# A change to a kernel

A Trainium2 kernel in raw Bass. Each change is traced through the code before it is run; then its result is given, and at the end why.

## The inputs

From the reference program:

~~~python
kernel_name = 'mk_decoder_postln_d1_seqx_r8_ee6d6b'
~~~

The reference program's inputs, by name, type and shape:

~~~text
x: float32 [2, 512, 128]
ctx_1024: float32 [2, 154, 128]
L0_attn_Wq: float32 [128, 128]
L0_attn_Wk: float32 [128, 128]
L0_attn_Wv: float32 [128, 128]
L0_attn_Wf: float32 [128, 16]
L0_attn_Wbet: float32 [128, 16]
L0_attn_Wo: float32 [128, 128]
L0_attn_delta: float32 [16]
L0_attn_lamb_params: float32 [128]
L0_attn_norm_weight: float32 [128]
L0_attn_gate_w1: float32 [128, 8]
L0_attn_gate_w2: float32 [8, 128]
L0_xattn_Wq: float32 [128, 128]
L0_xattn_bq: float32 [128]
L0_xattn_Wk: float32 [128, 128]
L0_xattn_bk: float32 [128]
L0_xattn_Wv: float32 [128, 128]
L0_xattn_bv: float32 [128]
L0_xattn_Wo: float32 [128, 128]
L0_xattn_bo: float32 [128]
L0_ffn_keys: float32 [16, 128]
L0_ffn_w1: float32 [16, 512, 128]
L0_ffn_b1: float32 [16, 512]
L0_ffn_w2: float32 [16, 128, 512]
L0_ffn_b2: float32 [16, 128]
L0_ffn_rw: float32 [16, 128]
L0_ffn_rb: float32 [16]
~~~

## The kernel

This version passes the check below. Parts that the changes do not touch are left out, as marked.

~~~python
from contextlib import ExitStack
import concourse.bass as bass
from concourse import mybir
F32 = mybir.dt.float32
F32R = mybir.dt.float32r
U32 = mybir.dt.uint32
ALU = mybir.AluOpType
ACT = mybir.ActivationFunctionType
AX = mybir.AxisListType
P = 128
B, S, D = 2, 512, 128
H, DH = 16, 8
TB = S // P
G = TB * H
NK = DH // 2 + 1
NR = NK + DH
NM = 2 * NK - 2
C = 154
CR = C - P
NQ = H // 4
# ... lines 21 to 29 left out
def bc(ap, axis, n):
    v = ap.unsqueeze(axis)
    shape = list(v.shape)
    shape[axis] = n
    return v.broadcast_to(tuple(shape))
def decoder_layer(nc, xTok, xT, ctxT, wqkv, wsmall, gw2, wo, cols, rowsb, xw, keysrw, b2, w1T, w2T, b1T, consts, out):
    ctx = ExitStack()
    with ctx:
        def sb(name, shape, dt=F32):
            return ctx.enter_context(nc.sbuf_tensor(name, shape, dt))
        def sem(name):
            return ctx.enter_context(nc.semaphore(name))
        def f(ap):
            return ap.bitcast(F32)
        PS = ctx.enter_context(nc.psum_tensor("PS", [P, 8, 512], F32))
        epst = sb("epst", [P, 2])
        x_sb = sb("x_sb", [P, B, TB, D])
        xT_sb = sb("xT_sb", [P, B, S])
        ctxT_sb = sb("ctxT_sb", [P, B, C])
        wqkv_sb = sb("wqkv_sb", [P, 3, D])
        wsmall_sb = sb("wsmall_sb", [P, 2 * H + DH])
        gw2_sb = sb("gw2_sb", [DH, D])
        wo_sb = sb("wo_sb", [P, D])
        cols_sb = sb("cols_sb", [P, 4 + 2 * NQ])
# ... lines 54 to 57 left out
        const_sb = sb("const_sb", [P, 3 * P + 2 * 2 * H + NQ * 4 + E])
        delta_col, normw_col, lowneg_col = (cols_sb[:, i:i + 1] for i in range(3))
        lamb_col = cols_sb[:, 3 + 2 * NQ:]
# ... lines 61 to 65 left out
        sel = const_sb[:, 3 * P:3 * P + 4 * H].rearrange("p (k n) -> p k n", k=2)
        hmask = const_sb[:, 3 * P + 4 * H:3 * P + 4 * H + NQ * 4].rearrange("p (q a) -> p q a", q=NQ)
        iota = const_sb[:, 3 * P + 4 * H + NQ * 4:]
        wq = wqkv_sb[:, 0, :]
        gw1 = wsmall_sb[:, 2 * H:2 * H + DH]
# ... lines 71 to 82 left out
        KS = sb("KS", [P, B, NQ, 4, C], F32R)
        Kr = sb("Kr", [P, B, NQ, 4, 32], F32R)
        Vm = sb("Vm", [P, B, H, 32])
        Vr = sb("Vr", [P, B, NQ, 4, 32])
# ... lines 87 to 90 left out
        fgt = sb("fgt", [P, S])
        gateT = sb("gateT", [P, B, S])
        kc = sb("kc", [P, S])
        qinv = sb("qinv", [P, B, G])
        Akk = sb("Akk", [P, DH, S])
# ... lines 96 to 104 stand in the diff
        orr = sb("orr", [P, S])
        attn = osq
        res = sb("res", [P, TB, D])
        stats = sb("stats", [P, TB, 6])
        mv = sb("mv", [P, TB, 2])
# ... lines 110 to 112 left out
        x1T = xsol
# ... lines 114 to 116 left out
        prob = [Pt[:, r, :] for r in range(4)] + [og[:], osq[:], orr[:], xsol[:]]
        Osb = sb("Osb", [P, NQ, S])
        rden = sb("rden", [P, TB * H])
        On = osq[:].rearrange("p (t k) -> p t k", k=DH)
        OnT = orr
        x2 = sb("x2", [P, B, TB, D])
        acc = x2
        x2H = sb("x2H", [P, B, S], F32R)
        x2L = sb("x2L", [P, B, S], F32R)
# ... lines 126 to 133 left out
        gates = sb("gates", [P, B * TB, E])
        gatesT = xsol[0:E, :]
# ... lines 136 to 143 left out
        kx = scratch[:, 0:NQ * B * C].rearrange("p (q n) -> p q n", q=NQ)
        vx = scratch[:, NQ * B * C:NQ * B * C + 2 * B * D].rearrange("p (k b n) -> p k b n", k=2, b=B)
        kE = scratch[:, 4 * S - E:]
        scratch = Osb[:].rearrange("p q s -> p (q s)")
        kxS = scratch[:, 0:NQ * B * C].bitcast(F32R).rearrange("p (q n) -> p q n", q=NQ)
        ctxR = scratch[:, NQ * B * C:NQ * B * C + B * 4 * 32].rearrange("p (b a n) -> p b a n", b=B, a=4)
# ... lines 150 to 162 stand in the diff
        ld_b1 = [sem(f"ld_b1_{i}") for i in range(2)]
        wh_ready = [sem(f"wh_ready_{i}") for i in range(2)]
        block = ctx.enter_context(nc.Block())
        N_X, N_FIRST, N_ATTN, N_LATE = 2, 5, 11, 6
        FRONT = (["k", "q", "ksum", "zb", "zf", ("rep", 0), ("rep", 1), "gh", ("rep", 2), ("rep", 3), ("rep", 4), "g2",
# ... lines 168 to 171 left out
        KEPT = 4
        FIRST_BANKS = {"k": 4, "q": 6, "ksum": 0, "zb": 1, "zf": 2, "gh": 5, "g2": 5, "qT": 7, "qss": 4}
        def front_bank(b, item):
            if isinstance(item, tuple):
                kind, n = item
# ... lines 177 to 183 stand in the diff
            return (sq, qsq, beta, kinv)[n - KEPT - 5]
        def score_bank(b, i):
            return (6, 7, 0)[i % 3] if b == 0 else 6 + i % 2
        STATES = [(0, 0)] + [(d, wrapped) for d in range(1, NK - 1) for wrapped in (0, 1)] + [(NK - 1, 0)]
        def state_copy(m):
            d, wrapped = STATES[m]
            i0, i1 = (DH - d, DH) if wrapped else (0, min(DH - d, d if d == NK - 1 else DH))
            first = d if not wrapped else (DH - d)
            entries = M[:].rearrange("p i j g -> p (i j) g")[:, first:first + (i1 - i0 - 1) * (DH + 2) + 1:DH + 2, :]
            return d, entries, i0, i1
        def state_read(b, d):
            return NM * b + max(m for m in range(NM) if STATES[m][0] == d) + 1
        def front_read(item, b):
            if isinstance(item, tuple):
                kind, n = item
                if kind == "rep" and b and n >= KEPT:
                    return "rep_sb", n - KEPT + 1
                return ("rep_used", NR * b + n + 1) if kind == "rep" else ("m_ready", state_read(b, n))
            return {"q": "qcp_ready", "qT": "qsq_ready", "qss": "qinv_ready", "k": "kcp_ready", "zb": "beta_ready",
                    "zf": "f_ready", "ksum": "kinv_ready", "gh": "ghc_ready", "g2": "gate_ready"}[item], b + 1
# ... lines 204 to 226 left out
        def _(sp):
            for n, (dst, src) in enumerate((
                    (wqkv_sb[:], wqkv), (xT_sb[:, 0], xT[:, 0]), (wsmall_sb[:], wsmall), (cols_sb[:], cols),
# ... lines 230 to 240 left out
            def second_weights(k, e, done, gelus):
                sp.wait_ge(s["gelu_ready"], gelus)
                sp.dma_start(b1_sb[:, k, :], of(b1T, e, "n")).then_inc(ld_b1[k], 16)
                sp.wait_ge(s["y_ready"], done)
# ... lines 245 to 249 left out
            sp.wait_ge(s["rep_sb"], NK - KEPT)
# ... lines 251 to 255 left out
            sp.wait_ge(s["rep_sb"], NR - KEPT)
# ... lines 257 to 269 left out
            for b in range(B):
                sp.wait_ge(s["fin_ready"], TB * (b + 1))
                sp.dma_start(out[:, b], fin[:, b]).then_inc(s["out_done"], 16)
            sp.wait_ge(s["out_done"], 16 * B)
        @block.tensor
        def _(pe):
# ... lines 276 to 278 left out
            def keep_warm(bank, n):
                for _ in range(n):
                    mm(PS[:, bank, :], ident, xT_sb[:, 0, :], start=True, stop=True)
            def front(b, item):
                n = FRONT[b].index(item)
                bank = front_bank(b, item)
                before = [x for x in FRONT[b][:n] if front_bank(b, x) == bank]
# ... lines 286 to 288 left out
                elif b:
                    name, value = front_read([x for x in FRONT[b - 1] if front_bank(b - 1, x) == bank][-1], b - 1)
# ... lines 291 to 293 left out
                if item == "q":
# ... lines 295 to 297 left out
                elif item == "qT":
                    inc(mm(o, wq, xt, start=True, stop=True), "qt_ready")
                elif item == "qss":
                    pe.wait_ge(s["qsq_ready"], b + 1)
                    for t in range(TB):
                        last = mm(o[:, t * H:(t + 1) * H], qsq[:, t * P:(t + 1) * P], sel[:, 0, 0:H],
                                  start=True, stop=True)
                    inc(last, "qss_ready")
                elif item == "k":
                    inc(mm(o, wqkv_sb[:, 1, :], xt, start=True, stop=True), "k_ready")
                elif item == "zb":
                    inc(mm(o, wfb[:, 1, :], xt, start=True, stop=True), "zb_ready")
                elif item == "zf":
                    inc(mm(o, wfb[:, 0, :], xt, start=True, stop=True), "zf_ready")
                elif item == "ksum":
                    pe.wait_ge(s["ksq_ready"], b + 1)
                    inc(mm(o, headones, sq, start=True, stop=True), "ksum_ready")
                elif item == "gh":
                    inc(mm(o[0:DH, :], gw1, xt, start=True, stop=True), "gh_ready")
                elif item == "g2":
                    pe.wait_ge(s["ghc_ready"], b + 1)
                    inc(mm(o, gw2_sb[:], gateh, start=True, stop=True), "g2_ready")
                elif item[0] == "rep":
                    n = item[1]
                    if (b, n) == (0, NK):
                        pe.wait_ge(s["wrepv_ready"], 1)
                    inc(mm(o, wrep[:, 0, n, :] if n < NK else wrep[:, 1, n - NK, :], xt, start=True, stop=True),
                        "rep_ready")
                else:
                    d = item[1]
                    if d == 0:
                        pe.wait_ge(s["kd_ready"], b + 1)
                    else:
                        pe.wait_ge(s["kk_ready"], NK * b + d + 1)
                    for t in range(TB):
                        last = nc.tensor.transpose(o[:, t * P:(t + 1) * P], Akk[:, d, t * P:(t + 1) * P], ident)
                    inc(last, "tr_ready")
# ... lines 335 to 340 stand in the diff
                for n in ns:
                    j = OUT_ORDER[n]
                    pe.wait_ge(s["okv_ready"], DH * b + n + 1)
                    inc(mm(PS[32 * (j // 2):32 * (j // 2) + 32, 5, :], sel[:, j % 2, :], Akv[:, j, :],
                           start=(j % 2 == 0), stop=(j % 2 == 1), tile_position=(0, 32 * (j // 2)),
                           skip_group_check=True), "oT_ready")
# ... lines 347 to 365 left out
            def score_maxima(b, ns):
                for n in ns:
# ... lines 368 to 372 left out
                    for k in range(2):
                        last = mm(PS[:, 4 + 2 * (n % 2) + k, 0:2 * C], QS[0:96, qd, t * P:(t + 1) * P],
# ... lines 375 to 402 left out
            def cross_step(b, i):
# ... lines 404 to 408 left out
                elif st == 4:
# ... lines 410 to 417 left out
            def norm_transposes(b):
                pe.wait_ge(s["on_ready"], b + 1)
                for t in range(TB):
                    last = nc.tensor.transpose(
                        PS[:, 4, t * P:(t + 1) * P],
                        On[:, t * H:(t + 1) * H, :].rearrange("p h k -> p (h k)"), ident)
# ... lines 424 to 443 left out
            def gate_transposes(b):
                pe.wait_ge(s["g_ready"], b + 1)
                for t in range(TB):
                    last = nc.tensor.transpose(PS[0:E, 4, t * P:(t + 1) * P], gates[:, b * TB + t, :], ident)
                inc(last, "gT_ready")
            def bias_rows(b):
                pe.wait_ge(s["gT_sb"], b + 1)
                pe.wait_ge(s["acc_init"], b) if b else pe.wait_ge(s["gelu_ready"], 3)
                for t in range(TB):
                    last = mm(PS[:, 5, t * P:(t + 1) * P], gatesT[:, t * P:(t + 1) * P], b2_sb[:], start=True, stop=True)
                inc(last, "acc_in_ready")
            def context_values():
                pe.wait_ge(s["ld_late"], 16 * N_LATE)
                pe.wait_ge(s["w3_ready"], 1)
                pe.wait_ge(s["keysq_ready"], 1)
                pe.wait_ge(s["qcp_ready"], 1)
                inc(mm(PS[:, 6, 0:E], onesq[:], keysq[:], start=True, stop=True), "key_ready")
                pe.wait_ge(s["ctxR_ready"], 1)
                pe.wait_ge(s["gate_ready"], 1)
                for b in range(B):
                    mm(PS[:, 5, b * D:(b + 1) * D], ctxT_sb[:, b, 0:P], xwv, start=True, stop=True)
                    last = mm(PS[:, 5, (B + b) * D:(B + b + 1) * D], ctxR[:, b, :, :].rearrange("p a n -> p (a n)"),
                              xwv, start=True, stop=True)
                inc(last, "vx_ready")
            def context_keys(qds):
                for qd in qds:
                    if qd == 0:
                        pe.wait_ge(s["kE_sb"], 1)
                    elif qd == 1:
                        pe.wait_ge(s["vx_sb"], 1)
                    else:
                        pe.wait_ge(s["kx_sb"], qd - 1)
                    inc(mm(PS[0:96, 6 - qd % 2, 0:B * C], w3[:, 1, qd, :, :].rearrange("p r n -> p (r n)"),
                           ctxT_sb[:].rearrange("p b c -> p (b c)"), start=True, stop=True), "kx_ready")
            def up_chunk(b, u, c, r=0):
# ... lines 479 to 481 left out
                if b == 0 and n >= FC or b == 1 and n < 2:
                    pe.wait_ge(s["gelu_ready"], n - FC + 1 if b == 0 and n < FC + 2 else FC * E * b + n - 1)
                elif b == 1 and n >= 4:
                    pe.wait_ge(s["gelu_ready"], r * FC + (FC * E * b + n - 3))
# ... lines 486 to 488 left out
                inc(mm(o, w1L[:, k, blk], x2H[:, b, :], start=False, stop=True), "h_ready")
            def down_block(b, u, t, r=0, bank=None):
                if t == 0:
                    pe.wait_ge(ld_w2[u % 2], r * 8 + 16 * ((E * b + u) // 2 + 1))
                    pe.wait_ge(s["gelu_ready"], r * FC + FC * (E * b + u + 1))
                    if 2 <= E * b + u < NKEPT + 2:
                        pe.wait_ge(s["y_sb"], u - 1)
                    elif E * b + u >= 2:
                        pe.wait_ge(s["acc_done"], r * TB + TB * (E * b + u - 1 - NKEPT))
# ... lines 498 to 501 left out
                if bank is not None:
                    inc(last, "last_y_ready")
                elif t == TB - 1:
                    inc(last, "y_ready")
            pe.wait_ge(s["zeros_ready"], 1)
            for _ in range(3):
                mm(PS[:, 7, :], zeros[:, 0:P], zeros, start=True, stop=True)
            pe.wait_ge(s["ld_x"], 16 * N_X)
            for item in FRONT[0][:2]:
                front(0, item)
            pe.wait_ge(s["ld_first"], 16 * (N_FIRST - N_X))
            pe.wait_ge(s["wrep_ready"], 1)
            for item in FRONT[0][2:5]:
                front(0, item)
            pe.wait_ge(s["wrep_ready"], 2 * NK)
            for item in FRONT[0][5:11]:
                front(0, item)
            pe.wait_ge(s["ld_attn"], 16 * (N_ATTN - N_FIRST))
            for item in FRONT[0][11:]:
                front(0, item)
                if item == ("tr", 1):
                    context_values()
                elif item == ("rep", 8):
                    context_keys(range(2))
                elif item == ("tr", 2):
                    context_keys(range(2, NQ))
# ... lines 528 to 534 stand in the diff
            solutions(0)
            head_outputs(0, range(DH))
            head_squares(0)
            front(1, ("rep", 3))
            attn_projection(0)
            front(1, ("rep", 4))
# ... lines 541 to 571 left out
            pe.wait_ge(s["rep_used"], 2 * NR)
            pe.wait_ge(s["m_ready"], 2 * NM)
# ... lines 574 to 620 left out
        def _(act):
            A = nc.scalar.activation
            count = {}
            def step(ins, name="act_chain"):
                ins.then_inc(s[name], 1)
                count[name] = count.get(name, 0) + 1
                act.wait_ge(s[name], count[name])
            def copy(dst, src, name):
                step(nc.scalar.copy(dst, src), name)
            def norm_tables(norm):
                nc.scalar.preload_act_table_set(LNEXP)
                norm(1)
            def rsqrt(dst, src, name, scale=1.0, eps=L2_EPS):
                step(A(dst, src, ACT.Ln, bias=epst[:, 0:1] if eps == L2_EPS else epst[:, 1:2], scale=scale))
                step(A(dst, dst, ACT.Exp, scale=-0.5), name)
# ... lines 636 to 641 stand in the diff
                step(A(sq, bank["k"], ACT.Square), "ksq_ready")
                if b:
                    act.wait_ge(s["kv_ready"], DH * b)
                    nc.scalar.copy(kbeta, bank["k"]).then_inc(s["kcp_ready"], 1)
                act.wait_ge(s["ksum_ready"], b + 1)
                rsqrt(kinv, bank["ksum"], "kinv_ready")
# ... lines 648 to 653 stand in the diff
                step(A(fgt[:], bank["zf"], ACT.Sigmoid, bias=delta_col), "f_ready")
                act.wait_ge(s["gh_ready"], b + 1)
                copy(gateh, bank["gh"][0:DH, :], "ghc_ready")
                if b:
                    act.wait_ge(s["qt_ready"], b + 1)
                    step(A(qsq, bank["qT"], ACT.Square), "qsq_ready")
                act.wait_ge(s["g2_ready"], b + 1)
                step(A(gateT[:, b, :], bank["g2"], ACT.Sigmoid), "gate_ready")
                if not b:
                    act.wait_ge(s["qt_ready"], b + 1)
                    step(A(qsq, bank["qT"], ACT.Square), "qsq_ready")
                nc.scalar.preload_act_table_set(LNEXP)
            def right_sides(b):
                dst = M[:, :, DH, :]
                if b == 0:
                    act.wait_ge(s["m_zero"], 1)
                    act.wait_ge(s["q_ready"], 1)
                    copy(dst, PS[:, front_bank(0, "q"), :].rearrange("p (g i) -> p i g", i=DH), "qcp_ready")
                else:
                    act.wait_ge(s["rep_used"], NR + KEPT + 5)
                    copy(dst, qtok.rearrange("p (g i) -> p i g", i=DH), "act_chain")
            def regularised(b):
                act.wait_ge(s["lamb_ready"], 1)
                act.wait_ge(s["kk_ready"], NK * b + 1)
                step(A(Akk[:, 0, :], Akk[:, 0, :], ACT.Identity, bias=lamb[:]), "kd_ready")
            def states(b, ms=range(NM)):
                for m in ms:
                    d, entries, i0, i1 = state_copy(m)
                    act.wait_ge(s["tr_ready"], NK * b + d + 1)
                    copy(entries, PS[:, front_bank(b, ("tr", d)), :].rearrange("p (g i) -> p i g", i=DH)[:, i0:i1, :],
                         "m_ready")
            def head_squares(b):
                act.wait_ge(s["og_ready"], b + 1)
                step(A(osq[:], og[:], ACT.Square), "ogsq_ready")
# ... lines 688 to 693 left out
            def x1_columns(b):
                act.wait_ge(s["x1T_ready"], b + 1)
                copy(x1T[:], PS[:, 4, :], "x1T_sb")
            def cross_queries(b):
                for n, qd in enumerate((1, 2, 3, 0)):
                    act.wait_ge(s["xq_ready"], NQ * b + n + 1)
                    step(A(QS[0:96, qd, :], PS[0:96, 4 + qd, :], ACT.Identity, bias=cols_sb[0:96, 3 + qd:4 + qd]),
                         "qh_ready")
            def maxima(b):
                act.wait_ge(s["nm_ready"], b + 1)
                act.wait_ge(s["v_ready"], B)
                copy(mh[96:P, :], PS[96:P, 4, :], "mh_ready")
            def exps(b, i):
                act.wait_ge(s["sc_ready"], 20 * b + i + 1)
                if (b, i) == (1, 1):
                    act.wait_ge(s["kept_done"], 3 * TB)
                if i >= 8:
                    act.wait_ge(s["pv_done"], 20 * b + i - 7)
                step(A(prob[i % 8], PS[:, score_bank(b, i), :], ACT.Exp, scale=SM_SCALE), "p_ready")
            def norm_columns(b):
                act.wait_ge(s["onT_ready"], b + 1)
                copy(OnT[:], PS[:, 4, :], "onT_sb")
            def token_squares(b):
                act.wait_ge(s["x2_ready"], TB * (b + 1))
                for t in range(TB):
                    step(A(osq[:, t * P:(t + 1) * P], x2[:, b, t, :], ACT.Square, accum_out=xsq[:, t:t + 1]),
# ... lines 720 to 725 stand in the diff
                    act.wait_ge(s["rep_ready"], NR * b + n + 1)
                    copy(rep_copy(n), PS[:, front_bank(b, ("rep", n)), :], "rep_sb")
            def x2_columns(b):
                act.wait_ge(s["x2T_ready"], b + 1)
                copy(x2H[:, b, :], PS[:, 6, :], "x2H_ready")
            def top_weights(b):
                act.wait_ge(s["w4_diff"], b + 1)
                step(A(w4[:], w4[:], ACT.Exp), "w4_ready")
            def gate_columns(b):
                act.wait_ge(s["gT_ready"], b + 1)
                copy(gatesT, PS[0:E, 4, :], "gT_sb")
            def gelu_chunk(b, u, c, r=0):
                n = FC * u + c
                act.wait_ge(s["h_ready"], r * FC + (FC * E * b + n + 1))
                if c == 0:
                    act.wait_ge(ld_b1[u % 2], r * 8 + 16 * ((E * b + u) // 2 + 1))
                    if E * b + u >= 2:
                        act.wait_ge(s["y_ready"], r + (E * b + u - 1))
                if (b, u, c) == (0, 1, 2):
                    act.wait_ge(s["kv_ready"], 2 * DH)
                A(hid[:, u % 2, c, :], PS[:, h_bank(b, n), :], ACT.Gelu, bias=b1_sb[:, u % 2, c:c + 1]).then_inc(
                    s["gelu_ready"], 1)
# ... lines 748 to 750 left out
            step(A(softtmp[:], lamb_col, ACT.Abs))
            step(A(softtmp[:], softtmp[:], ACT.Exp, scale=-1.0))
            step(A(softtmp[:], softtmp[:], ACT.Ln, bias=1.0), "lamb_ln")
            front(0)
            right_sides(0)
            act.wait_ge(s["ld_late"], 16 * N_LATE)
            step(A(keysq[:], keysrw_sb[:, 0, :], ACT.Square), "keysq_ready")
            query_norms(0)
            regularised(0)
            states(0, range(0, 3))
# ... lines 761 to 768 stand in the diff
            copy(vx.rearrange("p k b n -> p (k b n)"), PS[:, 5, :], "vx_sb")
            context_keys(range(2))
            states(0, range(3, 5))
# ... lines 772 to 785 stand in the diff
            head_squares(0)
            head_norms(0)
            layer_rstd(1)
            x1_columns(0)
            cross_queries(0)
            regularised(1)
# ... lines 792 to 798 left out
            states(1, range(3, NM))
# ... lines 800 to 803 left out
            def kept_outputs(u):
                act.wait_ge(s["y_ready"], u + 1)
                copy(KEPT_Y[u], PS[:, y_bank(u), :], "y_sb")
# ... lines 807 to 838 left out
        def _(pool):
            Gp = nc.gpsimd
            count = {}
            def step(ins, name="pool_chain"):
                ins.then_inc(s[name], 1)
                count[name] = count.get(name, 0) + 1
                pool.wait_ge(s[name], count[name])
            Gp.memset(epst[:, 0:1], L2_EPS)
            step(Gp.memset(epst[:, 1:2], NORM_EPS), "pool_set")
            pool.wait_ge(s["ld_first"], 16 * (N_FIRST - N_X))
# ... lines 849 to 859 stand in the diff
            pool.wait_ge(s["lamb_ln"], 1)
            step(Gp.tensor_scalar(lamb[:], lamb_col, 0.0, LAMBDA_LOWER, ALU.max, ALU.add))
            step(Gp.tensor_tensor(lamb[:], lamb[:], softtmp[:], ALU.add), "lamb_ready")
            pool.wait_ge(s["ld_late"], 16 * N_LATE)
            for k in range(2):
                last = Gp.tensor_copy(w3[:, k], bc(xw_sb[:, k, :].rearrange("p (q n) -> p q n", q=NQ), 2, 3))
                if k == 0:
                    step(last)
            step(last, "w3_ready")
            step(Gp.tensor_scalar(rcomb[:], keysrw_sb[:, 0, :], 2.0, None, ALU.mult))
            step(Gp.tensor_tensor(rcomb[:], rcomb[:], keysrw_sb[:, 1, :], ALU.add))
            step(Gp.tensor_copy(rcH[:], rcomb[:]))
# ... lines 872 to 881 stand in the diff
                                      bv_row.rearrange("p (h k) -> p h k", h=H), ALU.add))
                step(Gp.memset(Vm[:, b, :, DH:DH + 1], 1.0))
                for a in range(4):
                    rows = slice(32 * a, 32 * a + CR)
                    step(Gp.tensor_tensor(
# ... lines 887 to 889 left out
                    last = Gp.memset(Vr[rows, b, :, a, DH:DH + 1], 1.0)
# ... lines 891 to 893 left out
            def split(k, n):
# ... lines 895 to 897 left out
                Gp.tensor_tensor(chunks(w1H), chunks(w1_sb), bc(onesq[:], 1, FC), ALU.mult).then_inc(wh_ready[k], 1)
                pool.wait_ge(wh_ready[k], n + 1)
                Gp.tensor_tensor(w1L[:, k, :], w1_sb[:, k, :], f(w1H[:, k, :]), ALU.subtract).then_inc(
# ... lines 901 to 903 left out
            with pool.Fori(1, B * E // 2) as n:
                for k in range(2):
                    pool.wait_ge(s["h_ready"], n * (2 * FC) + (FC * (k - 1)))
                    split(k, n)
        @block.vector
        def _(dve):
            V = nc.vector
            count = {}
            def step(ins, name="dve_chain"):
                ins.then_inc(s[name], 1)
                count[name] = count.get(name, 0) + 1
                dve.wait_ge(s[name], count[name])
            def emit(ins, name="dve_chain"):
                ins.then_inc(s[name], 1)
                count[name] = count.get(name, 0) + 1
            def tt(o, a, c, op, name="dve_chain"):
                step(V.tensor_tensor(o, a, c, op), name)
            def flat(ap):
                return ap.rearrange("p t d -> p (t d)")
            def layer_stats(src=res, stats_done=False):
                for t in range(0 if stats_done else TB):
                    (step if t == TB - 1 else emit)(V.bn_stats(stats[:, t, :], src[:, t, :]))
                for t in range(TB):
                    last = V.bn_aggr(mv[:, t, :], stats[:, t, :])
                step(last, "stats_ready")
            def normalise(dst, signal, src=res):
                dve.wait_ge(s["rstd_ready"], count["stats_ready"])
                for t in range(TB):
                    (step if t == TB - 1 else emit)(
                        V.tensor_scalar(dst[:, t, :], src[:, t, :], mv[:, t, 0:1], rstd[:, t:t + 1],
                                        ALU.subtract, ALU.mult), signal)
            def unit_keys(b):
                dve.wait_ge(s["kinv_ready"], b + 1)
                if b == 0:
                    tt(kbeta, PS[:, front_bank(0, "k"), :], kinv, ALU.mult, "kcp_ready")
                else:
                    dve.wait_ge(s["kcp_ready"], b + 1)
                    tt(kbeta, kbeta, kinv, ALU.mult)
            def key_vectors(b):
                dve.wait_ge(s["beta_ready"], b + 1)
                tt(kbeta, kbeta, beta, ALU.mult)
                tt(kc[:], kbeta, kinv, ALU.mult, "kvec_ready")
                dve.wait_ge(s["f_ready"], b + 1)
            def scanned(b, n):
                return ("kk_ready", NK * b + n + 1) if n < NK else ("kv_ready", DH * b + n - NK + 1)
            def product(b, n, dst):
                if b and n >= KEPT:
                    dve.wait_ge(s["rep_sb"], n - KEPT + 1)
                    replicated = rep_copy(n)
                else:
                    dve.wait_ge(s["rep_ready"], NR * b + n + 1)
                    replicated = PS[:, front_bank(b, ("rep", n)), :]
                emit(V.tensor_tensor(dst, (kc if n < NK else kbeta)[:], replicated, ALU.mult), "rep_used")
            def recurrence(b, n, added):
                dve.wait_ge(s["rep_used"], NR * b + n + 1)
                name, _ = scanned(b, n)
                emit(V.tensor_tensor_scan(Akk[:, n, :] if n < NK else Akv[:, n - NK, :], fgt[:], added, 0.0,
                                          ALU.mult, ALU.add), name)
# ... lines 962 to 973 left out
            def scans(b):
                product(b, 0, places[0])
                for n in range(NR):
                    if n < NR - 1:
                        if n >= 2:
                            wait_scan(b, n - 2)
                        product(b, n + 1, places[(n + 1) % 3])
                    recurrence(b, n, places[n % 3])
# ... lines 982 to 991 stand in the diff
                    ni, nj = i1 - i0, DH + 1 - i0
                    if not ni:
                        continue
                    upd = tmp[:, 0:ni * nj * G].rearrange("p (i j g) -> p i j g", i=ni, j=nj)
                    if part in parts:
                        tt(upd, bc(M[:, k, i0:i1, :], 2, nj), bc(U[:, k, i0 - 1:, :], 1, ni), ALU.mult)
                    if part + 1 in parts:
                        tt(M[:, i0:i1, i0:, :], M[:, i0:i1, i0:, :], upd, ALU.subtract)
            def substitute(b):
                y = U[:, :, DH - 1, :]
                for j in range(DH - 1, 0, -1):
                    upd = tmp[:, 0:j * G].rearrange("p (i g) -> p i g", i=j)
                    tt(upd, U[:, 0:j, j - 1, :], bc(y[:, j, :], 1, j), ALU.mult)
                    tt(y[:, 0:j, :], y[:, 0:j, :], upd, ALU.subtract)
                dve.wait_ge(s["qinv_ready"], b + 1)
                tt(xsol[:].rearrange("p (g i) -> p i g", i=DH), y, bc(qinv[:, b, :], 1, DH), ALU.mult, "solved")
            def outputs(b):
                dve.wait_ge(s["qsT_ready"], b + 1)
                for j in OUT_ORDER:
                    emit(V.tensor_tensor(Akv[:, j, :], Akv[:, j, :], PS[:, 4, :], ALU.mult), "okv_ready")
            def gated(b):
                dve.wait_ge(s["oT_ready"], DH * (b + 1))
                dve.wait_ge(s["gate_ready"], b + 1)
                tt(og[:], PS[:, 5, :], gateT[:, b, :], ALU.mult, "og_ready")
            def head_normed(b):
                dve.wait_ge(s["ogr_ready"], b + 1)
                step(V.scalar_tensor_tensor(attn[:], og[:], normw_col, orr[:], ALU.mult, ALU.mult), "attn_ready")
            def attn_residual(b):
                dve.wait_ge(s["attny_ready"], b + 1)
                tt(flat(res[:]), flat(x_sb[:, b]), PS[:, 7, :], ALU.add)
                layer_stats()
            def x1_rows(b):
                normalise(x1, "x1_ready")
                tt(x1b, x1, bc(bo_row, 1, TB), ALU.add)
            def cross_queries(b):
                for n, qd in enumerate((1, 2, 3, 0)):
                    dve.wait_ge(s["qh_ready"], NQ * b + n + 1)
                    step(V.scalar_tensor_tensor(QS[64:96, qd, :], PS[64:96, 4 + qd, :], cols_sb[64:96, 3 + qd:4 + qd],
                                                f(QS[64:96, qd, :]), ALU.add, ALU.subtract), "ql_ready")
            def score_maxima(b, ns):
                for n in ns:
# ... lines 1033 to 1036 left out
                    tile = PS[:, k:k + 2, 0:2 * C].rearrange("p k (h c) -> p k h c", h=2)
                    (step if n == NQ * TB - 1 else emit)(
                        V.tensor_reduce(heads, tile, AX.X, ALU.max, negate=True), "mx_ready")
# ... lines 1040 to 1042 left out
                step(V.tensor_copy(m[:, :, :, 4:8], m[:, :, :, 0:4]), "nmx_ready")
            def maxima(b):
                dve.wait_ge(s["mh_ready"], b + 1)
                step(V.scalar_tensor_tensor(mh[96:P, :], f(mh[96:P, :]), lowneg_col[96:P], PS[96:P, 4, :],
                                            ALU.mult, ALU.add))
                step(V.tensor_copy(QS[96:P, :, :], bc(f(mh[96:P, :]), 1, NQ)), "qm_ready")
            def head_sums(b, qd):
                dve.wait_ge(s["pv_done"], 20 * b + 5 * (qd + 1))
                step(V.tensor_copy(Osb[:, qd, :], PS[:, 4 + qd % 2, :]), "ox_sb")
            def head_rows(b):
                dve.wait_ge(s["xt_ready"], TB * (b + 1))
                T = PS[:, 4:8, :].rearrange("p t (h w) -> p (t h) w", w=32)
                step(V.reciprocal(rden[:], T[:, :, DH]))
                tt(On, T[:, :, 0:DH], bc(rden[:], 2, DH), ALU.mult, "on_ready")
            def cross_residual(b):
                dve.wait_ge(s["xy_ready"], b + 1)
                tt(flat(res[:]), flat(x1b), PS[:, 5, :], ALU.add)
# ... lines 1060 to 1062 left out
            def x2_low(b):
                dve.wait_ge(s["x2H_ready"], b + 1)
                tt(x2L[:, b, :], PS[:, 6, :], f(x2H[:, b, :]), ALU.subtract, "x2L_ready")
            def keep_logits(b):
                dve.wait_ge(s["lg_ready"], b + 1)
                dve.wait_ge(s["cE_ready"], 1)
                tt(logit[:], PS[:, 7, 0:TB * E].rearrange("p (t e) -> p t e", t=TB), bc(cE[:], 1, TB), ALU.add)
            def choose(b):
                dve.wait_ge(s["xsq_ready"], TB * (b + 1))
                tt(logit[:], logit[:], bc(xsq[:], 2, E), ALU.subtract)
                for t in range(TB):
                    step(V.max(top8[:, t, :], logit[:, t, :]))
                tt(w4[:], top8[:, :, 0:TOPK], bc(top8[:, :, 0], 2, TOPK), ALU.subtract, "w4_diff")
                for t in range(TB):
                    step(V.max_index(idx8[:, t, :], top8[:, t, :], logit[:, t, :]))
                step(V.tensor_copy(idx4[:], idx8[:, :, 0:TOPK]))
                tt(oneh[:], bc(iota, 1, TB * TOPK), bc(idx4[:].rearrange("p t r -> p (t r)"), 2, E), ALU.is_equal)
            def weigh(b):
                dve.wait_ge(s["w4_ready"], b + 1)
                step(V.tensor_reduce(wsum[:], w4[:], AX.X, ALU.add))
                step(V.reciprocal(wsum[:], wsum[:]))
                tt(w4[:], w4[:], bc(wsum[:], 2, TOPK), ALU.mult)
                tt(oneh[:], oneh[:], bc(w4[:].rearrange("p t r -> p (t r)"), 2, E), ALU.mult)
                step(V.tensor_reduce(gates[:, b * TB:(b + 1) * TB, :],
                                     oneh[:].rearrange("p (t r) e -> p t e r", t=TB), AX.X, ALU.add), "g_ready")
            def sums_done(kept, units):
                dve.wait_ge(s["kept_done"], TB * kept)
                dve.wait_ge(s["acc_done"], TB * units)
            def accumulate_kept(u):
                dve.wait_ge(s["y_sb"], u + 1)
                sums_done(u, direct[0])
                for t in range(TB):
                    V.scalar_tensor_tensor(acc[:, 0, t, :], KEPT_Y[u][:, t * P:(t + 1) * P], gates[:, t, u:u + 1],
                                           acc[:, 0, t, :], ALU.mult, ALU.add).then_inc(s["kept_done"], 1)
            def start_sums(b):
                dve.wait_ge(s["acc_in_ready"], b + 1)
                if b == 0:
                    sums_done(NKEPT, direct[0])
                tt(flat(acc[:, b]), flat(x2[:, b]), PS[:, 5, :], ALU.add, "acc_init")
            def accumulate(b, u, gate, r=0):
                dve.wait_ge(s["y_ready"], r + (E * b + u + 1))
                for t in range(TB):
                    V.scalar_tensor_tensor(acc[:, b, t, :], PS[:, y_bank(u), t * P:(t + 1) * P],
                                           gate[:, t:t + 1], acc[:, b, t, :], ALU.mult, ALU.add).then_inc(
                                               s["acc_done"], 1)
            step(V.memset(zeros, 0.0), "zeros_ready")
            dve.wait_ge(s["ld_first"], 16 * (N_FIRST - N_X))
            step(V.tensor_copy(wfb[:].rearrange("p k (h i) -> p (k h) i", h=H), bc(wsmall_sb[:, 0:2 * H], 2, DH)),
                 "wrep_ready")
            wk_heads = wqkv_sb[:, 1, :].rearrange("p (h j) -> p h j", h=H)
            for d in range(NK):
                rolled = wrep[:, 0, d, :].rearrange("p (h i) -> p h i", h=H)
                emit(V.tensor_copy(rolled[:, :, 0:DH - d], wk_heads[:, :, d:DH]), "wrep_ready")
                if d:
                    emit(V.tensor_copy(rolled[:, :, DH - d:DH], wk_heads[:, :, 0:d]), "wrep_ready")
# ... lines 1118 to 1127 stand in the diff
            key_vectors(1)
            products(0, 1)
            head_normed(0)
            products(2)
            attn_residual(0)
            x1_rows(0)
# ... lines 1134 to 1170 left out
            for k in range(DH):
                eliminate(1, k)
            substitute(1)
# ... lines 1174 to 1196 left out
            def loop_unit(u, i):
                r = i * 2
                src = gates[:, TB:, :].rearrange("p t (n u) -> p t n u", u=2)[:, :, bass.ds(i, 1), u]
                V.tensor_copy(gslot[:, u, :], src.rearrange("p t o -> p (t o)")).then_inc(s["gslot_ready"], 1)
                dve.wait_ge(s["gslot_ready"], r + (u + 1))
                accumulate(1, u, gslot[:, u, :], r)
                dve.wait_ge(s["acc_done"], r * TB + TB * (E + u + 1 - NKEPT))
            def output(b, stats_done=False):
# ... lines 1205 to 1207 left out
                normalise(fin[:, b], "fin_ready", acc[:, b])
# ... lines 1209 to 1213 left out
            dve.wait_ge(s["acc_done"], TB * (2 * E - 1 - NKEPT))
            for t in range(TB):
                dve.wait_ge(s["last_y_ready"], t + 1)
                V.scalar_tensor_tensor(acc[:, 1, t, :], PS[:, LAST_BANKS[t], t * P:(t + 1) * P],
                                       gates[:, TB + t, E - 1:E], acc[:, 1, t, :], ALU.mult, ALU.add).then_inc(
                                           s["acc_done"], 1)
                dve.wait_ge(s["acc_done"], TB * (2 * E - 1 - NKEPT) + t + 1)
                (step if t == TB - 1 else emit)(V.bn_stats(stats[:, t, :], acc[:, 1, t, :]))
            output(1, stats_done=True)
_OUTS = [((B, S, D), "float32")]
def kernel(**inputs):
# ... lines 1225 to 1230 left out
    def token_blocks(v):
        return v.reshape(B, TB, P, D).transpose(2, 0, 1, 3)
# ... lines 1233 to 1236 left out
    by_feature = np.arange(P).reshape(H, DH).T.reshape(P)
# ... lines 1238 to 1241 left out
    consts = np.zeros((P, 3 * P + 4 * H + NQ * 4 + E), np.float32)
    consts[:, 0:P] = np.eye(P)
    consts[:, P:2 * P] = r[:, None] // DH == r[None, :] // DH
    consts[:, 2 * P:3 * P] = r[:, None] % H == r[None, :] % H
    for k in range(2):
        consts[:, 3 * P + 2 * k * H + k * H:3 * P + 2 * k * H + (k + 1) * H] = r[:, None] // DH == np.arange(H)
# ... lines 1248 to 1280 left out
~~~

## The check

Each version is built for the chip and then run in the instruction-level simulator with its race detector on. The run must end, and the outputs must be finite and agree with the reference within bounds. A version can fail by a data race, a semaphore race, a deadlock, NaN or inf, wrong values, a read of memory that it has not written, or a refusal by the build. The simulator fills memory that was never written with NaN and refuses most reads of bytes that still belong to an earlier tile.

## Change 1, to the kernel above

~~~diff
--- before.py
+++ after.py
@@ -96,9 +96,11 @@
         Akv = sb("Akv", [P, DH, S])
         M = sb("M", [P, DH, DH + 1, G])
         U = Akk[:].rearrange("p k (j g) -> p k j g", g=G)
+        GV = G - H
         tmp = sb("tmp", [P, 24 * G])
         zeros = tmp[:, 0:512]
         rpiv = sb("rpiv", [P, G])
+        minus = sb("minus", [P, H])
         xsol = sb("xsol", [P, S])
         og = sb("og", [P, S])
         osq = sb("osq", [P, S])
@@ -150,13 +152,13 @@
         names = """ld_x ld_first ld_attn ld_late kv_ready pool_set wrepv_ready w3_ready ctxR_ready lamb_ln lamb_ready
         wrep_ready k_ready q_ready zb_ready zf_ready gh_ready g2_ready ksum_ready ksq_ready kcp_ready ghc_ready beta_ready
         f_ready gate_ready qt_ready qsq_ready qcp_ready kinv_ready qinv_ready kvec_ready qss_ready kd_ready
-        rep_ready rep_used rep_sb eliminated zeros_ready kk_ready tr_ready m_ready solved qsT_ready okv_ready oT_ready og_ready
+        rep_ready rep_used rep_sb zeros_ready kk_ready tr_ready m_ready solved qsT_ready okv_ready oT_ready og_ready
         ogsq_ready ogms_ready ogr_ready attn_ready attny_ready stats_ready rstd_ready x1_ready x1T_ready x1T_sb
         xq_ready qh_ready ql_ready ms_ready mx_ready nmx_ready nm_ready mh_ready qm_ready sc_ready p_ready pv_done
         ox_sb xt_ready on_ready onT_ready onT_sb xy_ready x2_ready x2T_ready x2H_ready x2L_ready lg_ready xsq_ready
-        m_zero w4_diff w4_ready g_ready gT_ready gT_sb acc_in_ready acc_init keysq_ready key_ready kE_sb kx_ready kx_sb
+        m_zero w4_diff w4_ready g_ready gT_ready gT_sb acc_in_ready acc_init keysq_ready key_ready kE_sb kx_ready kxH_ready kx_sb
         vx_ready vx_sb rc_ready ks_ready v_ready cE_ready kxS_ready ws_ready gslot_ready
-        dve_chain act_chain pool_chain h_ready gelu_ready y_ready y_sb last_y_ready kept_done acc_done out_done fin_ready"""
+        dve_chain act_chain pool_chain factors_ready factors_kept solved_last h_ready gelu_ready y_ready y_sb last_y_ready kept_done acc_done out_done fin_ready"""
         s = {n: sem(n) for n in names.split()}
         ld_w1 = [sem(f"ld_w1_{i}") for i in range(2)]
         ld_w2 = [sem(f"ld_w2_{i}") for i in range(2)]
@@ -177,7 +179,12 @@
                 if b:
                     return 1 + n % 3 if kind == "rep" else (2, 3, 1, 2, 3)[n]
                 return (n + 3) % 4 if kind == "rep" else (7, 4)[n % 2]
-            return FRONT[1].index(item) % 4 if b else FIRST_BANKS[item]
+            return FRONT[1].index(item) % 2 if b else FIRST_BANKS[item]
+        def factor_row(k):
+            row = PS[:, 2 + k % 2, 0:(DH - k) * GV].rearrange("p (j g) -> p j g", g=GV)
+            return row, PS[:, 2 + k % 2, DH * GV:(DH + 1) * GV]
+        first_y = PS[:, 4, 0:DH * GV].rearrange("p (i g) -> p i g", g=GV)
+        first_upd = PS[:, 5:8, :].rearrange("p b n -> p (b n)")
         def rep_copy(n):
             if n < KEPT + 5:
                 return M[:].rearrange("p i j g -> p (i j g)")[:, (n - KEPT) * S:(n - KEPT + 1) * S]
@@ -335,6 +342,8 @@
             def solutions(b):
                 pe.wait_ge(s["solved"], b + 1)
                 for t in range(TB):
+                    if b == 0 and t == TB - 1:
+                        pe.wait_ge(s["solved_last"], 1)
                     last = nc.tensor.transpose(PS[:, 4, t * P:(t + 1) * P], xsol[:, t * P:(t + 1) * P], ident)
                 inc(last, "qsT_ready")
             def head_outputs(b, ns):
@@ -528,7 +537,7 @@
             for item in FRONT[1][:9]:
                 front(1, item)
             pe.wait_ge(s["kx_sb"], NQ)
-            pe.wait_ge(s["eliminated"], 1)
+            pe.wait_ge(s["factors_kept"], DH)
             for n in range(3):
                 front(1, ("rep", n))
             keep_warm(5, 3)
@@ -636,6 +645,13 @@
             def query_norms(b):
                 act.wait_ge(s["qss_ready"], b + 1)
                 rsqrt(qinv[:, b, :], PS[:, front_bank(b, "qss"), 0:G], "qinv_ready")
+            def factors(ks):
+                for k in ks:
+                    row, _ = factor_row(k)
+                    act.wait_ge(s["factors_ready"], k + 1)
+                    if k < DH - 1:
+                        copy(U[:, k, k:DH - 1, 0:GV], row[:, 0:DH - 1 - k, :], "act_chain")
+                    copy(first_y[:, k, :], row[:, DH - 1 - k, :], "factors_kept")
             def front(b):
                 bank = {x: PS[:, front_bank(b, x), :] for x in FRONT[b]}
                 act.wait_ge(s["k_ready"], b + 1)
@@ -648,6 +664,7 @@
                 if b:
                     act.wait_ge(s["q_ready"], b + 1)
                     copy(qtok, bank["q"], "qcp_ready")
+                    factors(range(0, 1))
                 act.wait_ge(s["zb_ready"], b + 1)
                 step(A(beta, bank["zb"], ACT.Sigmoid), "beta_ready")
                 act.wait_ge(s["zf_ready"], b + 1)
@@ -720,6 +737,7 @@
                          "xsq_ready")
             def rep_copies(b):
                 act.wait_ge(s["solved"], b)
+                act.wait_ge(s["solved_last"], b)
                 for n in range(KEPT, NR):
                     if n == KEPT + 5:
                         act.wait_ge(s["kvec_ready"], b + 1)
@@ -761,8 +779,10 @@
             def context_keys(qds):
                 for qd in qds:
                     act.wait_ge(s["kx_ready"], qd + 1)
-                    step(A(kx[0:96, qd, :], PS[0:96, 6 - qd % 2, 0:B * C], ACT.Identity,
-                           bias=cols_sb[0:96, 3 + NQ + qd:4 + NQ + qd]), "kx_sb")
+                    A(kxS[0:96, qd, :], PS[0:96, 6 - qd % 2, 0:B * C], ACT.Identity,
+                      bias=cols_sb[0:96, 3 + NQ + qd:4 + NQ + qd]).then_inc(s["kxH_ready"], 1)
+                    step(A(kx[32:64, qd, :], PS[32:64, 6 - qd % 2, 0:B * C], ACT.Identity,
+                           bias=cols_sb[32:64, 3 + NQ + qd:4 + NQ + qd]), "kx_sb")
             act.wait_ge(s["key_ready"], 1)
             copy(kE, PS[:, 6, 0:E], "kE_sb")
             act.wait_ge(s["vx_ready"], 1)
@@ -772,14 +792,19 @@
             context_keys(range(2, NQ))
             states(0, range(5, NM))
             front(1)
+            factors(range(1, 2))
             act.wait_ge(s["kxS_ready"], 1)
             for b in range(B):
                 for qd in range(NQ):
+                    if b == 0 and qd:
+                        factors((range(2, 3), range(3, 4), range(4, 6))[qd - 1])
                     for a in range(4):
                         A(KS[:, b, qd, a, :], f(kxS[:, qd, b * C:(b + 1) * C]), ACT.Copy,
                           scale=hmask[:, qd, a:a + 1]).then_inc(s["act_chain"], 1)
                         count["act_chain"] += 1
                 act.wait_ge(s["act_chain"], count["act_chain"])
+                if b == 0:
+                    factors(range(6, DH))
                 copy(Kr[:, b, :, :, 0:CR].rearrange("p q a n -> p (q a) n"),
                      f(KS[:, b, :, :, P:C]).rearrange("p q a n -> p (q a) n"), "ks_ready")
             query_norms(1)
@@ -849,11 +874,13 @@
             step(Gp.tensor_copy(wrep[:, 1, :, :].rearrange("p j (h i) -> p j h i", h=H),
                                 bc(wqkv_sb[:, 2, :].rearrange("p (h j) -> p j h", h=H), 3, DH)), "wrepv_ready")
             Gp.memset(onesq[:], 1.0)
+            Gp.memset(minus[:], -1.0)
             Gp.memset(f(Kr[:]), 0.0)
             Gp.memset(Vr[:], 0.0)
             Gp.memset(nmx[:], 0.0)
             Gp.memset(Vm[:], 0.0)
             step(Gp.memset(M[:], 0.0), "m_zero")
+            step(Gp.memset(f(kxS[96:P]), 1.0))
             step(Gp.memset(ctxR, 0.0))
             pool.wait_ge(s["ld_attn"], 16 * (N_ATTN - N_FIRST))
             step(Gp.tensor_copy(ctxR[:, :, :, 0:CR], bc(ctxT_sb[:, :, P:C], 2, 4)), "ctxR_ready")
@@ -872,10 +899,24 @@
             step(Gp.tensor_tensor(rcL[:], rcomb[:], f(rcH[:]), ALU.subtract), "rc_ready")
             pool.wait_ge(s["kE_sb"], 1)
             step(Gp.tensor_tensor(cE[:], rb_row, kE, ALU.subtract), "cE_ready")
-            pool.wait_ge(s["kx_sb"], NQ)
-            step(Gp.tensor_copy(kxS[0:96], kx[0:96]))
-            step(Gp.memset(f(kxS[96:P]), 1.0))
-            step(Gp.tensor_tensor(kxS[32:64], kx[32:64], f(kxS[32:64]), ALU.subtract), "kxS_ready")
+            pool.wait_ge(s["m_ready"], NM)
+            Ml, Ul = M[:, :, :, GV:], U[:, :, :, GV:]
+            for k in range(DH):
+                n = DH - 1 - k
+                step(Gp.tensor_tensor(rpiv[:, GV:], Ml[:, k, k, :], minus[:], ALU.pow))
+                step(Gp.tensor_tensor(Ul[:, k, k:, :], Ml[:, k, k + 1:, :], bc(rpiv[:, GV:], 1, n + 1), ALU.mult))
+                if n:
+                    upd = tmp[:, 512:512 + n * (n + 1) * H].rearrange("p (i j g) -> p i j g", i=n, j=n + 1)
+                    step(Gp.tensor_tensor(upd, bc(Ml[:, k, k + 1:DH, :], 2, n + 1), bc(Ul[:, k, k:, :], 1, n), ALU.mult))
+                    step(Gp.tensor_tensor(Ml[:, k + 1:, k + 1:, :], Ml[:, k + 1:, k + 1:, :], upd, ALU.subtract))
+            yl = Ul[:, :, DH - 1, :]
+            for j in range(DH - 1, 0, -1):
+                upd = tmp[:, 512:512 + j * H].rearrange("p (i g) -> p i g", i=j)
+                step(Gp.tensor_tensor(upd, Ul[:, 0:j, j - 1, :], bc(yl[:, j, :], 1, j), ALU.mult))
+                step(Gp.tensor_tensor(yl[:, 0:j, :], yl[:, 0:j, :], upd, ALU.subtract))
+            pool.wait_ge(s["qinv_ready"], 1)
+            step(Gp.tensor_tensor(xsol[:].rearrange("p (g i) -> p i g", i=DH)[:, :, GV:], yl,
+                                  bc(qinv[:, 0, GV:], 1, DH), ALU.mult), "solved_last")
             pool.wait_ge(s["vx_sb"], 1)
             for b in range(B):
                 step(Gp.tensor_tensor(Vm[:, b, :, 0:DH], vx[:, 0, b, :].rearrange("p (h k) -> p h k", h=H),
@@ -982,10 +1023,41 @@
                 dve.wait_ge(s["kv_ready"], DH * (b + 1))
             def states_copied(b):
                 dve.wait_ge(s["m_ready"], NM * (b + 1))
+            def key_rows():
+                dve.wait_ge(s["kx_sb"], NQ)
+                dve.wait_ge(s["kxH_ready"], NQ)
+                tt(kxS[32:64], kx[32:64], f(kxS[32:64]), ALU.subtract, "kxS_ready")
+            def eliminate_first(k):
+                n = DH - 1 - k
+                row, rp = factor_row(k)
+                if k >= 2:
+                    dve.wait_ge(s["factors_kept"], k - 1)
+                step(V.reciprocal(rp, M[:, k, k, 0:GV]))
+                tt(row, M[:, k, k + 1:, 0:GV], bc(rp, 1, n + 1), ALU.mult, "factors_ready")
+                cut = k + 1 + (n // 2 if n >= 4 else n)
+                for i0, i1 in ((k + 1, cut), (cut, DH)):
+                    ni, nj = i1 - i0, DH + 1 - i0
+                    if not ni:
+                        continue
+                    upd = first_upd[:, 0:ni * nj * GV].rearrange("p (i j g) -> p i j g", i=ni, j=nj)
+                    tt(upd, bc(M[:, k, i0:i1, 0:GV], 2, nj), bc(row[:, i0 - 1 - k:, :], 1, ni), ALU.mult)
+                    tt(M[:, i0:i1, i0:, 0:GV], M[:, i0:i1, i0:, 0:GV], upd, ALU.subtract)
+            def substitute_first():
+                last_y = factor_row(DH - 1)[0][:, 0, :]
+                dve.wait_ge(s["factors_kept"], DH - 1)
+                for j in range(DH - 1, 0, -1):
+                    upd = tmp[:, 0:j * GV].rearrange("p (i g) -> p i g", i=j)
+                    tt(upd, U[:, 0:j, j - 1, 0:GV], bc(last_y if j == DH - 1 else first_y[:, j, :], 1, j), ALU.mult)
+                    if j == DH - 1:
+                        dve.wait_ge(s["factors_kept"], DH)
+                    tt(first_y[:, 0:j, :], first_y[:, 0:j, :], upd, ALU.subtract)
+                dve.wait_ge(s["qinv_ready"], 1)
+                tt(xsol[:].rearrange("p (g i) -> p i g", i=DH)[:, :, 0:GV], first_y,
+                   bc(qinv[:, 0, 0:GV], 1, DH), ALU.mult, "solved")
             def eliminate(b, k, parts=range(5)):
                 n = DH - 1 - k
                 if 0 in parts:
-                    step(V.reciprocal(rpiv[:], M[:, k, k, :]), "eliminated" if k == DH - 1 else "dve_chain")
+                    step(V.reciprocal(rpiv[:], M[:, k, k, :]))
                     tt(U[:, k, k:, :], M[:, k, k + 1:, :], bc(rpiv[:], 1, n + 1), ALU.mult)
                 cut = k + 1 + (n // 2 if n >= 4 else n)
                 for part, i0, i1 in ((1, k + 1, cut), (3, cut, DH)):
@@ -1118,10 +1190,11 @@
             unit_keys(0)
             key_vectors(0)
             scans(0)
+            key_rows()
             states_copied(0)
             for k in range(DH):
-                eliminate(0, k)
-            substitute(0)
+                eliminate_first(k)
+            substitute_first()
             outputs(0)
             unit_keys(1)
             gated(0)
~~~

### Trace

1. The diff, in order.
   - Names: `GV = G - H` = 64 - 16 = 48; new SBUF `minus` [P,16].
   - Semaphores: `eliminated` removed; `kxH_ready`, `factors_ready`, `factors_kept`, `solved_last` added.
   - Banks: batch 1 front items move from `% 4` to `% 2` (banks 0, 1). `factor_row` uses banks 2 and 3, `first_y` bank 4, `first_upd` banks 5 to 7.
   - PE: `solutions` waits on `solved_last` for the last block; the reps of batch 1 wait on `factors_kept >= DH` instead of `eliminated`.
   - ACT: `factors` copies rows out of PSUM; `rep_copies` waits on `solved_last`; `context_keys` writes `kxS` and `kx[32:64]`; factor calls are interleaved.
   - Pool: `kxS[96:P]` memset moves earlier; Pool solves g = 48..63.
   - DVE: `key_rows`, `eliminate_first`, `substitute_first`.

2. Sizes. Row 0 takes 8*48 = 384 floats, and `rp` sits at 384:432, under 512. `first_upd` holds 1536. For k=0, n=7 and cut=4: 3*8*48 = 1152, then 4*5*48 = 960. For k=3, cut=6: 2*5*48 = 480. For k=7, n=0 and both ranges are empty. The Pool update at k=0 is 7*8*16 = 896 floats, so `tmp[512:1408]` fits in 1536. SBUF growth is one 64-byte row.

3. Operand legality. Does any DVE instruction take two PSUM tensor inputs, which the Trainium skill's PSUM page says reads the second as zeros? The row product has M and `rp`; the update has M and `row`; the subtraction has M and `upd`. Substitution has U with `last_y` or `first_y`, then `first_y` with `tmp`. Each has one PSUM input, all F32. Pool touches only M, U, `tmp`, `rpiv`, `minus`, `qinv` and `xsol`, all SBUF. Legal.

4. Initial writers. `minus` is set by Pool before the stepped `m_zero`, so Pool has waited past it. `kxS[96:P]` is set by Pool before `ctxR_ready`; PE waits for that before `vx_ready`, ACT waits for `vx_ready` before its context keys, and DVE waits for `kx_sb` and `kxH_ready` before `kxS_ready`. The bytes exist before KS is built. `kx` now exists only in rows 32:64, and `key_rows` reads only those.

5. Could ACT and DVE block each other? ACT calls `factors(range(0,1))` inside front(1). DVE reaches `factors_ready` 1 after scans(0), `kx_sb` 4 and `m_ready` 8, the last two posted by ACT earlier. ACT then waits for 2; DVE k=1 needs no kept row. DVE k=2 waits for kept 1, k=5 for kept 4, k=7 for kept 6. After KS qd=3, ACT has done rows 4 and 5, then `factors(range(6, DH))`. Each wait has an earlier producer. PE's nine front items precede its `factors_kept >= 8`. `act_chain` counts agree: every KS instruction adds one to `count`, and `copy` adds one and waits. No cycle among the printed lines.

6. Does reuse of a factor bank lose data? Rows 0 and 2 share bank 2. DVE waits for `factors_kept` 1 before writing row 2, so ACT has read row 0. Row 7 shares bank 3 with row 5 and waits for kept 6. The data is preserved.

7. Do ACT and DVE touch a factor bank together? After `factors_ready` k+1, ACT copies from `row` while DVE computes `tt(upd, bc(M...), bc(row[...]))`, reading the same bank and partitions. Nothing separates those reads. The Trainium skill's PSUM page says two different engines collide on one bank and quadrant, ScalarE read with VectorE read included. Whether the check reports read against read is not settled by that, so a conflict involving a write is sought.

8. Which banks does PE write after its new gate? `front(1, ("rep", n))` for n = 0, 1, 2 gives `1 + n % 3` = banks 1, 2, 3. Then `keep_warm(5, 3)` writes bank 5. Bank 5: the last `first_upd` use is at k=6, stepped before `factors_ready` 8, which ACT needs for kept 8. Ordered. Bank 2: row 6 is read by DVE at k=6 and by ACT for kept 7, both before kept 8. Ordered. Bank 3 holds row 7.

9. Who reads row 7? ACT copies it to `first_y[:, 7]`, and that copy posts kept 8. DVE also reads it: `last_y = factor_row(DH - 1)[0][:, 0, :]`, bank 3 columns 0:48. DVE waits for `factors_kept` 7 and issues `tt(upd, U[:, 0:7, 6, 0:GV], bc(last_y, 1, 7), ...)`, a 7*48 = 336 element read. Its wait for kept 8 stands only after this multiply, before the subtraction. The multiply increments `dve_chain`, which PE does not wait on here.

10. Is PE's bank 3 write ordered after that DVE read by another wait? Kept 8 comes from ACT's copy, which needs only `factors_ready` 8, posted before the DVE multiply is issued. The nine earlier FRONT[1] items are in banks 0 and 1, so rep 2 has no predecessor in bank 3. The printed branch then uses FRONT[0]'s last bank 3 user: rep n with (n+3)%4 = 3, at most rep 12, hence `rep_used` up to 13, reached during scans(0), before elimination. Lines 286 to 288 and 291 to 293 are left out; the printed part gives no link to substitution. Reps 0 and 1 delay rep 2, but duration is not an order. The old `eliminated` gate needed no cover for this read, since U was in SBUF; now the pivot row lies in the bank that PE takes.

11. Remaining places. Bank 4: ACT writes `first_y[7]` while DVE reads bank 3 and writes SBUF; DVE's first access to `first_y` follows kept 8. `solutions(0)` overwrites bank 4 only after `solved`. Pool and DVE halves of M, U and `xsol` are disjoint in g, and `solved_last` covers the last block. Pool's use of `tmp[512:]` waits for `m_ready` 8 and not for `kv_ready`; the definition of `places` is left out, so whether the value scans still use those bytes is not decided.

12. Weighing. Spaces, operands and progress close. PE's rep 2 write to PS bank 3 against DVE's `last_y` read is unordered in the printed semaphore graph, and the factor-bank reads by ACT and DVE overlap in time as well. Values may well come out right on the simulated timing, yet a detector of unordered accesses should report the write against the read. The forecast is a data race in PSUM.

Verdict before the run: it fails with a data race (chance of passing: 19 in 100).

### Result

The version failed with a data race.

~~~text
PsumBankConflict: PSUM bank conflict (core 0): Activation READ(PS) and the earlier DVE READ(PS) both use PSUM bank 2, partitions 0-31, and nothing orders them: the earlier instruction is DVE instruction #44 and engine Activation is only synchronized with DVE instructions through #43.
Prior Instruction I-2743 : DVE TensorTensor wait:S[factors_ready]>=1 out=[dt.float32@PS_set+2560:[[4096, 128], [1, 1152]]] in=[dt.float32@M_set+64:[[4608, 128], [64, 3], [0, 8], [1, 48]], dt.float32@PS_set+1024:[[4096, 128], [0, 3], [1, 384]]] op=AluOpType.mult  update:S[dve_chain]++1
Current Instruction I-1737 : ACT TensorCopy wait:S[factors_ready]>=1 out=[dt.float32@Akk_set:[[4096, 128], [64, 7], [1, 48]]] in=[dt.float32@PS_set+1024:[[4096, 128], [1, 336]]]  update:S[act_chain]++1
~~~

## Trying a fix

Step 7's overlap is the message: in PS bank 2, Activation I-1737 needs only factors_ready 1, posted before DVE #44, I-2743, reads row 0. The signal must follow DVE's last row read. Steps 9 and 10 give row 7's variant; step 11's tmp overlap is not decided by the printed lines, so Pool waits too.

~~~diff
--- before.py
+++ after.py
@@ -901,4 +901,5 @@
             step(Gp.tensor_tensor(cE[:], rb_row, kE, ALU.subtract), "cE_ready")
             pool.wait_ge(s["m_ready"], NM)
+            pool.wait_ge(s["kv_ready"], DH)
             Ml, Ul = M[:, :, :, GV:], U[:, :, :, GV:]
             for k in range(DH):
@@ -1034,5 +1035,5 @@
                     dve.wait_ge(s["factors_kept"], k - 1)
                 step(V.reciprocal(rp, M[:, k, k, 0:GV]))
-                tt(row, M[:, k, k + 1:, 0:GV], bc(rp, 1, n + 1), ALU.mult, "factors_ready")
+                tt(row, M[:, k, k + 1:, 0:GV], bc(rp, 1, n + 1), ALU.mult, "dve_chain" if n else "factors_ready")
                 cut = k + 1 + (n // 2 if n >= 4 else n)
                 for i0, i1 in ((k + 1, cut), (cut, DH)):
@@ -1041,14 +1042,12 @@
                         continue
                     upd = first_upd[:, 0:ni * nj * GV].rearrange("p (i j g) -> p i j g", i=ni, j=nj)
-                    tt(upd, bc(M[:, k, i0:i1, 0:GV], 2, nj), bc(row[:, i0 - 1 - k:, :], 1, ni), ALU.mult)
+                    tt(upd, bc(M[:, k, i0:i1, 0:GV], 2, nj), bc(row[:, i0 - 1 - k:, :], 1, ni), ALU.mult,
+                       "factors_ready" if i1 == DH else "dve_chain")
                     tt(M[:, i0:i1, i0:, 0:GV], M[:, i0:i1, i0:, 0:GV], upd, ALU.subtract)
             def substitute_first():
-                last_y = factor_row(DH - 1)[0][:, 0, :]
-                dve.wait_ge(s["factors_kept"], DH - 1)
+                dve.wait_ge(s["factors_kept"], DH)
                 for j in range(DH - 1, 0, -1):
                     upd = tmp[:, 0:j * GV].rearrange("p (i g) -> p i g", i=j)
-                    tt(upd, U[:, 0:j, j - 1, 0:GV], bc(last_y if j == DH - 1 else first_y[:, j, :], 1, j), ALU.mult)
-                    if j == DH - 1:
-                        dve.wait_ge(s["factors_kept"], DH)
+                    tt(upd, U[:, 0:j, j - 1, 0:GV], bc(first_y[:, j, :], 1, j), ALU.mult)
                     tt(first_y[:, 0:j, :], first_y[:, 0:j, :], upd, ALU.subtract)
                 dve.wait_ge(s["qinv_ready"], 1)
~~~

Exactly one non-empty range per k below 7 ends at DH, so factors_ready still reaches 8, now after the last DVE read of each row. Row 7 is read only by ACT, before kept 8, which also frees bank 3 for PE. DVE at k waits for kept k-1, so no cycle appears. Pool's added wait ends with scans(0). The remaining risk is a hidden conflict resting on left-out bank or scratch definitions, which weighs moderately. Chance of passing: 77 in 100.

The patched version passed the check.

The run confirms that the check passes with `"factors_ready" if i1 == DH` on each row's last multiply; the patched version was not run on a chip. The conflict is cured. Given up are the overlap of ACT's copy with that row's multiplies, and Pool's start before `kv_ready` 8. That Pool wait guesses at the left-out `places` and was not tested alone, nor was the `last_y` hunk. "DVE at k waits for kept k-1" holds from k=2.

## Why change 1 failed

The deciding rule comes from the message: two engines' accesses to one PSUM bank and partitions must be ordered, even when both only read. A semaphore that says a row is written does not say that its producer has finished reading it. Before the change `eliminate` kept its rows in `U`, in SBUF, and ACT copied none of them, so the banks held no factor row that two engines could read.

A chip would be exposed too. The Trainium skill's PSUM page measures ScalarE read with VectorE read on one bank and quadrant: `PSUM_COLLISION`, status 1004, and mostly wrong reader data. This kernel on a chip: not run.

The trace in hindsight. Step 7 decided it, naming the very kind of pair that the message reports, but left open whether two reads count; the message settles that they do. Step 12 then ranked another pair first: "a detector of unordered accesses should report the write against the read" did not foresee this run's report, which is a read against a read.

The second fault, PE's rep 2 write to bank 3 against `last_y`, was not shown by a run. The patched version lacks it on the printed lines: DVE takes the last solution from `first_y` in bank 4 after `factors_kept` 8, and ACT's reads of row 7 come before the post that PE waits for. Step 10 rested on left-out lines, including the FRONT[1] order.

The results do not settle step 11's doubt about `places` and `tmp`: the first run stopped at the bank conflict, and the passing run already had Pool's wait for `kv_ready`.

To carry over. When a change makes a second engine copy a PSUM row that the producer goes on reading, check that every access of the producer to that bank and quadrant is ordered against the copy. Either the releasing semaphore is posted by the producer's last access there or only once that access is complete (a trailing nop's increment does not show that), or the producer's later accesses wait until the copy is done. ScalarE and VectorE accesses to one bank and quadrant collide, two reads included.
